# A change to a kernel

A Trainium2 kernel in Tile for eight cores. Each change is traced through the code before it is run; then its result is given, and at the end why.

## The inputs

From the reference program:

~~~python
kernel_name = 'mk_prb_d1_jaxref_r8_58dbd1'
~~~

The reference program's inputs, by name, type and shape, before any split over the cores:

~~~text
L0_attn_x: bfloat16 [16, 512, 128]
L0_attn_ln_g: bfloat16 [128]
L0_attn_ln_b: bfloat16 [128]
L0_attn_Wq: bfloat16 [128, 128]
L0_attn_bq: bfloat16 [128]
L0_attn_Wk: bfloat16 [128, 128]
L0_attn_bk: bfloat16 [128]
L0_attn_Wv: bfloat16 [128, 128]
L0_attn_bv: bfloat16 [128]
L0_ffn_router_w: bfloat16 [8, 128]
L0_ffn_expert_bias: bfloat16 [8]
L0_ffn_w1: bfloat16 [8, 256, 128]
L0_ffn_w3: bfloat16 [8, 256, 128]
L0_ffn_w2: bfloat16 [8, 128, 256]
L0_ffn_sw1: bfloat16 [2, 256, 128]
L0_ffn_sw3: bfloat16 [2, 256, 128]
L0_ffn_sw2: bfloat16 [2, 128, 256]
~~~

## The kernel

This version passes the check below. Parts that the changes do not touch are left out, as marked.

~~~python
import ml_dtypes
import numpy as np
from concourse import mybir
import concourse.bass as bass
F32 = mybir.dt.float32
BF = mybir.dt.bfloat16
I32 = mybir.dt.int32
U32 = mybir.dt.uint32
AF = mybir.ActivationFunctionType
ALU = mybir.AluOpType
AX = mybir.AxisListType
EPS = 1e-5
SHIFT = 60.0
SAFE_BOUND = 132.0
NT = 23
def input_shard_spec():
    return {"L0_attn_x": (("core_a", "core_b", "hbm"), None, None)}
def _consts():
    p = np.arange(128)
    ident = np.eye(128)
    blockones = (p[:, None] // 8 == np.arange(16)[None, :]).astype(np.float64)
    sel = np.zeros((128, 64))
# ... lines 23 to 25 left out
    before = (p[:, None] < p[None, :]).astype(np.float64)
    row = np.tile(p[None, :].astype(np.float64), (128, 1))
# ... lines 28 to 37 left out
    iota = np.tile(np.arange(8, dtype=np.float32)[None, :], (128, 1))
    e = np.arange(8)
    before8 = np.tile((e[None, :] < e[:, None]).astype(np.float32).reshape(1, 64), (128, 1))
    iota24 = np.tile(np.arange(24, dtype=np.float32)[None, :], (128, 1))
    fc = np.concatenate(
        [mk, iota, np.eye(128), spare, 1.0 - spare, before8, p[:, None], iota24], axis=1
    ).astype(np.float32)
    return bfc, fc
def kernel(tc, ins, outs):
# ... lines 47 to 52 left out
    xn_d = nc.dram_tensor("xn_dram", [1024, 128], BF)
    y_d = nc.dram_tensor("y_dram", [128 * NT, 128], F32)
    with tc.sbuf_pool(name="sb", bufs=1) as sb, tc.sbuf_pool(name="work", bufs=2) as wk, tc.sbuf_pool(
        name="pp", bufs=15
    ) as pp, tc.sbuf_pool(name="wp", bufs=4) as wpool, tc.sbuf_pool(name="gp", bufs=3) as gp, tc.psum_pool(name="psS", bufs=3) as psS, tc.psum_pool(name="psB", bufs=1) as psB:
        x_sb = sb.tile([128, 2, 4, 128], BF, name="x_sb")
        for b in range(2):
            nc.sync.dma_start(out=x_sb[:, b], in_=x[b].rearrange("(p j) d -> p j d", p=128))
        bfc = sb.tile([128, 976], BF, name="bfc")
        nc.scalar.dma_start(out=bfc[:, 0:208], in_=bfc_d[:, 0:208])
        fc = sb.tile([128, 237], F32, name="fc")
        ident, blk, sel = bfc[:, 0:128], bfc[:, 128:144], bfc[:, 144:208]
        before, row128 = bfc[:, 208:336], bfc[:, 336:464]
# ... lines 66 to 69 left out
        w1s = sb.tile([128, 4, 128], BF, name="w1s")
        w3s = sb.tile([128, 4, 128], BF, name="w3s")
        w2s = sb.tile([128, 2, 2, 128], BF, name="w2s")
        wcat = sb.tile([128, 3, 16, 128], BF, name="wcat")
        xg = sb.tile([128, 24, 128], BF, name="xg")
        w2r = xg[:, 0:16].rearrange("p (a e) d -> p a e d", a=2)
        wts = {}
        xrT = sb.tile([128, 2, 512], BF, name="xrT")
        wqkv = sb.tile([128, 3, 128], BF, name="wqkv")
        def tload(dst, src):
            nc.sync.dma_start(out=dst, in_=src, transpose=True)
# ... lines 81 to 86 left out
        def late_loads():
            tload(wcat[:, 0].rearrange("p t h -> p (t h)"), ins["L0_ffn_w1"].rearrange("e h d -> (e h) d"))
            tload(wcat[:, 1].rearrange("p t h -> p (t h)"), ins["L0_ffn_w3"].rearrange("e h d -> (e h) d"))
            tload(w2r.rearrange("p a e d -> p a (e d)"), ins["L0_ffn_w2"].rearrange("e d h -> (e d) h"))
            for a in range(2):
                nc.sync.dma_start(out=wcat[:, 2].rearrange("p (e a) d -> p a e d", a=2)[:, a], in_=w2r[:, a])
            nc.sync.dma_start(out=bfc[:, 464:976], in_=bfc_d[:, 464:976])
        def small_loads():
            tload(w3s[:].rearrange("p t h -> p (t h)"), ins["L0_ffn_sw3"].rearrange("e h d -> (e h) d"))
            tload(w2s[:].rearrange("p a e d -> p a (e d)"), ins["L0_ffn_sw2"].rearrange("e d h -> (e d) h"))
        vecs = sb.tile([128, 3], BF, name="vecs")
        for i, n in enumerate(("L0_attn_ln_g", "L0_attn_ln_b", "L0_attn_bq")):
            nc.gpsimd.dma_start(out=vecs[:, i : i + 1], in_=ins[n][:].rearrange("(p o) -> p o", o=1))
        bv = sb.tile([128, 128], BF, name="bv")
# ... lines 101 to 103 left out
        rw_n = sb.tile([8, 128], BF, name="rw_n")
        nc.gpsimd.dma_start(out=rw_n[:], in_=ins["L0_ffn_router_w"][:, :])
        eb = sb.tile([128, 8], BF, name="eb")
# ... lines 107 to 109 left out
        epsc = sb.tile([128, 1], F32, name="epsc")
        nc.vector.memset(epsc[:, 0:1], EPS)
        onesb = sb.tile([128, 128], BF, name="onesb")
        nc.vector.memset(onesb[:], 1.0)
        kg = sb.tile([128, 4, 2, 512], BF, name="kg")
        vp = sb.tile([128, 2, 4, 16, 32], BF, name="vp")
        def clear_v(b, eng):
            eng.memset(vp[:, b].rearrange("p k h c -> p (k h c)").bitcast(F32), 0.0)
            eng.memset(vp[:, b, :, :, 8:9], 1.0)
        clear_v(0, nc.vector)
        warm = sb.tile([128, 2], F32, name="warm")
        nc.scalar.activation(warm[:, 0:1], epsc[:, 0:1], AF.Sqrt)
        bc = lambda ap, sh: ap.to_broadcast(sh)
        mv = sb.tile([128, 2, 4, 2], F32, name="mv")
        rs = sb.tile([128, 2, 2, 4], F32, name="rs")
        xn = sb.tile([128, 2, 4, 128], BF, name="xn")
        xb = sb.tile([128, 2, 4, 128], BF, name="xb")
        xnT = sb.tile([128, 2, 512], BF, name="xnT")
        xaT = sb.tile([128, 2, 512], BF, name="xaT")
        sts = sb.tile([128, 2, 4, 6], F32, name="sts")
        def stat(b, j):
            nc.vector.bn_stats(sts[:, b, j], x_sb[:, b, j])
        def aggr(b, j):
            nc.vector.bn_aggr(mv[:, b, j], sts[:, b, j])
        ve = sb.tile([128, 2, 2, 4], F32, name="ve")
        mhalf = sb.tile([128, 8], F32, name="mhalf")
        nc.vector.memset(mhalf[:], -0.5)
        def var_eps(b, kind):
            if kind:
                nc.vector.tensor_scalar(ve[:, b, 1], mv[:, b, :, 1], 1.0 + EPS, EPS * EPS, ALU.mult, ALU.add)
            else:
                nc.vector.tensor_scalar(ve[:, b, 0], mv[:, b, :, 1], EPS, None, ALU.add)
        def rstd_pow(out_, in_):
            nc.gpsimd.tensor_tensor(out_, in_, mhalf[:, 0 : in_.shape[1]], ALU.pow)
        nmr = sb.tile([128, 2, 4], F32, name="nmr")
        def norm_rows(b, kind, js=range(4)):
            dst = (xn, xb)[kind]
            for j in js:
                rstd = rs[:, b, kind, j : j + 1]
                if b == 0:
                    nc.vector.tensor_scalar(
                        dst[:, b, j], x_sb[:, b, j], mv[:, b, j, 0:1], rstd, ALU.subtract, ALU.mult
                    )
                else:
                    nc.gpsimd.tensor_scalar(
                        dst[:, b, j], x_sb[:, b, j], rstd, nmr[:, kind, j : j + 1], ALU.mult, ALU.add
                    )
        tps = {}
        def norm_t(b, kind, tag):
            tp = tps[b, kind] = bank(tag, BF, "tp")
            for j in range(4):
                nc.tensor.transpose(tp[:, j * 128 : j * 128 + 128], (xn, xb)[kind][:, b, j], ident)
        def norm_evac(b, kind):
            if kind == 0:
                if b == 0:
                    nc.scalar.activation(xnT[:, b], tps[b, 0][:], AF.Copy)
                else:
                    nc.vector.tensor_copy(xnT[:, b], tps[b, 0][:])
            else:
                nc.vector.tensor_scalar(xaT[:, b], tps[b, 1][:], vecs[:, 0:1], vecs[:, 1:2], ALU.mult, ALU.add)
        def bank(tag, dtype=F32, name="bk"):
            return (psS if tag == "S" else psB).tile([128, 512], dtype, name=name, tag=tag)
        scr = sb.tile([128, 2048], BF, name="scr")
        ggs = sb.tile([128, 2, 4, 512], BF, name="ggs")
        th = scr[:].bitcast(F32).rearrange("p (a t) -> p a t", a=2)
        opened = []
        def open_gate(dst, hp, w):
            nc.scalar.activation(th[:, :, 0:w], hp[:, :, 0:w], AF.Tanh, scale=0.5)
            opened.append((dst, hp, w))
        def shut_gate():
            for dst, hp, w in opened:
                nc.vector.scalar_tensor_tensor(dst, th[:, :, 0:w], 1.0, hp[:, :, 0:w], ALU.add, ALU.mult)
            opened.clear()
        def shared_h1(b, pair):
            hp = psS.tile([128, 2, 512], F32, name="hp", tag="S")
            u = 2 * pair
            for i in range(2):
                nc.tensor.matmul(hp[:, i], lhsT=w1s[:, u + i], rhs=xnT[:, b], start=True, stop=True)
            if b == 0:
                nc.scalar.activation(ggs[:, b, u : u + 2], hp[:], AF.Silu)
            else:
                open_gate(ggs[:, b, u : u + 2], hp, 512)
        def shared_h3(b, u, tag):
            h3 = bank(tag, name="h3")
            nc.tensor.matmul(h3[:], lhsT=w3s[:, u], rhs=xnT[:, b], start=True, stop=True)
            nc.vector.tensor_tensor(ggs[:, b, u], h3[:], ggs[:, b, u], ALU.mult)
        base = sb.tile([128, 2, 4, 128], F32, name="base")
        def shared_w2(b, tag, qts=range(4)):
            fp = bank(tag, name="fp")
            for qt in qts:
                for u in range(4):
                    nc.tensor.matmul(
                        fp[:, qt * 128 : qt * 128 + 128],
                        lhsT=ggs[:, b, u, qt * 128 : qt * 128 + 128],
                        rhs=w2s[:, u % 2, u // 2],
                        start=(u == 0),
                        stop=(u == 3),
                    )
            bv_ = base[:, b].rearrange("p q d -> p (q d)")
            xv = x_sb[:, b].rearrange("p q d -> p (q d)")
            if b == 0:
                nc.vector.tensor_tensor(bv_, fp[:], xv, ALU.add)
            else:
                nc.vector.scalar_tensor_tensor(bv_, fp[:], 0.5, xv, ALU.mult, ALU.add)
        idx = sb.tile([128, 24], U32, name="idx")
        s_u = sb.tile([128, 2, 8], U32, name="s_u")
        wch = sb.tile([128, 2, 8], F32, name="wch")
        ek = sb.tile([1, 24], I32, name="ek")
        xgT, ggr = {}, {}
        gg1 = sb.tile([128, 2, 512], BF, name="gg1")
        ysb = sb.tile([128, 512], F32, name="ysb")
        yg = wcat[:, 0:2].rearrange("p m u d -> p (m u d)").bitcast(F32).rearrange("p (t c d) -> p t c d", t=8, c=2)
        def tiles(g):
            return range(4 * g, min(4 * g + 4, NT))
        def dispatch(g):
            for k in tiles(g):
                nc.gpsimd.indirect_dma_start(
                    out=xg[:, k],
                    out_offset=None,
                    in_=xn_d[:, :],
                    in_offset=bass.IndirectOffsetOnAxis(ap=idx[:, k : k + 1], axis=0),
                )
        def fetch(g):
            wts[g] = wpool.tile([128, 4, 3, 2, 128], BF, name="wt")
            for i, k in enumerate(tiles(g)):
                v = nc.values_load(
                    ek[0:1, k : k + 1],
                    engines=[mybir.EngineType.SP],
                    min_val=0,
                    max_val=14,
                    skip_runtime_bounds_check_because="clamped to 7 and doubled when computed",
                )
                nc.sync.dma_start(out=wts[g][:, i], in_=wcat[:, :, bass.ds(v, 2)])
        def turn(g):
            n = len(tiles(g))
            xgT[g] = gp.tile([128, 4, 128], BF, name="xgT")
            nc.sync.dma_start(
                out=xgT[g][:, 0:n], in_=xg[:, 4 * g : 4 * g + n].rearrange("p a d -> p (a d)"), transpose=True
            )
        def routed_h1(g):
            hp = psS.tile([128, 2, 512], F32, name="hp", tag="S")
            w = 128 * len(tiles(g))
            for h in range(2):
                for i, k in enumerate(tiles(g)):
                    nc.tensor.matmul(
                        hp[:, h, 128 * i : 128 * i + 128],
                        lhsT=wts[g][:, i, 0, h],
                        rhs=xgT[g][:, i],
                        start=True,
                        stop=True,
                    )
            ggr[g] = gg1
            open_gate(ggr[g][:, :, 0:w], hp, w)
        def routed_h3(g, h, tag):
            h3 = bank(tag, name="h3")
            w = 128 * len(tiles(g))
            for i, k in enumerate(tiles(g)):
                nc.tensor.matmul(
                    h3[:, 128 * i : 128 * i + 128], lhsT=wts[g][:, i, 1, h], rhs=xgT[g][:, i], start=True, stop=True
                )
            nc.vector.tensor_tensor(ggr[g][:, h, 0:w], h3[:, 0:w], ggr[g][:, h, 0:w], ALU.mult)
        def routed_w2(g, tag):
            yp = bank(tag, name="y")
            n = len(tiles(g))
            for i, k in enumerate(tiles(g)):
                for h in range(2):
                    nc.tensor.matmul(
                        yp[:, 128 * i : 128 * i + 128],
                        lhsT=ggr[g][:, h, 128 * i : 128 * i + 128],
                        rhs=wts[g][:, i, 2, h],
                        start=(h == 0),
                        stop=(h == 1),
                    )
            nc.vector.tensor_copy(ysb[:, 0 : 128 * n], yp[:, 0 : 128 * n])
            nc.sync.dma_start(
                out=y_d[512 * g : 512 * g + 128 * n, :].rearrange("(a p) d -> p a d", p=128),
                in_=ysb[:, 0 : 128 * n].rearrange("p (a d) -> p a d", d=128),
            )
        def collect(t):
            for c in range(2):
                nc.gpsimd.indirect_dma_start(
                    out=yg[:, t, c],
                    out_offset=None,
                    in_=y_d[:, :],
                    in_offset=bass.IndirectOffsetOnAxis(ap=s_u[:, c, t : t + 1], axis=0),
                )
        def combine(t):
            for c in range(2):
                bt = base[:, t // 4, t % 4]
                nc.vector.scalar_tensor_tensor(bt, yg[:, t, c], wch[:, c, t : t + 1], bt, ALU.mult, ALU.add)
        qT = sb.tile([128, 2, 512], BF, name="qT")
        qx = sb.tile([128, 3, 2, 512], BF, name="qx")
        kT = sb.tile([128, 2, 512], BF, name="kT")
        kc = sb.tile([128, 2, 512], BF, name="kc")
        nkb = sb.tile([128, 2], F32, name="nkb")
        def QG(g, b, cols, r):
            return qT[r, b, cols] if g == 0 else qx[r, g - 1, b, cols]
        ps = {}
        bqs = sb.tile([128, 1], F32, name="bqs")
        def q_part(b, tag):
            pq = bank(tag, name="pq")
            nc.tensor.matmul(pq[:], lhsT=wqkv[:, 0], rhs=xaT[:, b], start=True, stop=True)
            ps["q", b] = pq
        def q_evac(b):
            if b == 0:
                nc.scalar.activation(qT[:, b], ps["q", b][:], AF.Identity, bias=bqs[:], scale=8.0**-0.5)
            else:
                nc.vector.tensor_scalar(qT[:, b], ps["q", b][:], vecs[:, 2:3], 8.0**-0.5, ALU.add, ALU.mult)
        def q_copies(b):
            nc.sync.dma_start(out=qx[:, :, b], in_=qT[:, b].unsqueeze(1).to_broadcast([128, 3, 512]))
        def k_part(b, tag):
            pk = bank(tag, name="pk")
            nc.tensor.matmul(pk[:], lhsT=wqkv[:, 1], rhs=xaT[:, b], start=True, stop=True)
            ps["k", b] = pk
        def k_evac(b):
            nc.vector.tensor_scalar(
                kT[:, b], ps["k", b][:], 1.0, 0.0, ALU.mult, ALU.add, accum_out=nkb[:, b : b + 1]
            )
            nc.vector.tensor_scalar(nkb[:, b : b + 1], nkb[:, b : b + 1], -1.0 / 512, None, ALU.mult)
        def k_centre(b):
            eng = nc.vector
            eng.tensor_scalar(kc[:, b], kT[:, b], 1.0, nkb[:, b : b + 1], ALU.mult, ALU.add)
        def k_mask(b, gs):
            for g in gs:
                if b or g == 0:
                    nc.vector.tensor_scalar(
                        kg[:, g, b], kT[:, b], nkb[:, b : b + 1], kmask[:, g : g + 1], ALU.add, ALU.mult
                    )
                else:
                    nc.gpsimd.tensor_scalar(kg[:, g, b], kc[:, b], kmask[:, g : g + 1], 0.0, ALU.mult, ALU.add)
        def v_part(b, tag):
            pv = psB.tile([128, 4, 128], F32, name="pv", tag=tag)
            for kt in range(4):
                nc.tensor.matmul(
                    pv[:, kt], lhsT=xaT[:, b, kt * 128 : kt * 128 + 128], rhs=wqkv[:, 2], start=True, stop=True
                )
            ps["v", b] = pv
        def v_evac(b):
            nc.vector.tensor_tensor(
                vp[:, b, :, :, 0:8],
                ps["v", b][:].rearrange("p k (h d) -> p k h d", d=8),
                bc(bv[:].rearrange("p (h d) -> p h d", d=8).unsqueeze(1), [128, 4, 16, 8]),
                ALU.add,
            )
        rt = {}
        def router_a(tag):
            rp = bank(tag, BF, "rp")
            nc.tensor.transpose(rp[:, 0:8], rw_n[:], ident[0:8, 0:8])
            rt["rwT"] = sb.tile([128, 8], BF, name="rwT")
            nc.vector.tensor_copy(rt["rwT"][:], rp[:, 0:8])
        def router_mm(tag):
            rwT = rt["rwT"]
            lp = rt["lp"] = psB.tile([128, 9, 8], F32, name="lp", tag=tag)
            for t in range(8):
                lhs = xrT[:, t // 4].rearrange("d (p j) -> d j p", j=4)[:, t % 4]
                nc.tensor.matmul(lp[:, t], lhsT=lhs, rhs=rwT[:], start=True, stop=True)
            nc.tensor.matmul(lp[:, 8], lhsT=onesb[:], rhs=rwT[:], start=True, stop=True)
        def router_steps():
            lp = rt["lp"]
            S = [128, 8, 8]
            ls = sb.tile([128, 9, 8], F32, name="ls")
            nc.vector.tensor_copy(ls[:], lp[:])
            yield
            lg = sb.tile(S, F32, name="lg")
            t1 = sb.tile(S, F32, name="t1")
# ... lines 375 to 388 left out
            mx = sb.tile(S, F32, name="mx")
            ix = sb.tile(S, U32, name="ix")
            for t in range(8):
                nc.vector.max(mx[:, t], lg[:, t])
            yield
            df = rt["df"] = sb.tile([128, 8], F32, name="df")
# ... lines 395 to 398 left out
            oh = sb.tile([128, 2, 8, 8], F32, name="oh")
# ... lines 400 to 402 left out
            m = sb.tile([128, 64], BF, name="m")
            flat = lambda ap: ap.rearrange("p t e -> p (t e)")
            nc.vector.tensor_tensor(m[:], flat(oh[:, 0]), flat(oh[:, 1]), ALU.add)
            yield
            rk = bank(rt["tag"], name="rk")
            nc.tensor.matmul(rk[:, 64:72], lhsT=onesb[:], rhs=m[:, 0:8], start=True, stop=False, skip_group_check=True)
            for t in range(1, 8):
                nc.tensor.matmul(
                    rk[:, 64:72], lhsT=onesb[:], rhs=m[:, 8 * t : 8 * t + 8], start=False, stop=(t == 7),
                    skip_group_check=True,
                )
            nc.tensor.matmul(rk[:, 0:64], lhsT=before, rhs=m[:], start=True, stop=False, skip_group_check=True)
            for t in range(1, 8):
                nc.tensor.matmul(
                    rk[:, 8 * t : 64], lhsT=onesb[:], rhs=m[:, 0 : 64 - 8 * t], start=False, stop=(t == 7),
                    skip_group_check=True,
                )
            nq = sb.tile([128, 8], F32, name="nq")
            nc.vector.tensor_scalar(nq[:], rk[:, 64:72], 1.0 / 128, None, ALU.mult)
            yield
            c88 = sb.tile(S, F32, name="c88")
            nc.vector.tensor_tensor(c88[:], bc(iota8.unsqueeze(1), S), bc(nq[:].unsqueeze(2), S), ALU.is_lt)
            te = sb.tile([128, 8], F32, name="te")
            nc.vector.tensor_reduce(te[:], c88[:], op=ALU.add, axis=AX.X)
            yield
            b88 = before8.rearrange("p (e f) -> p e f", e=8)
            nc.vector.tensor_tensor(c88[:], b88, bc(te[:].unsqueeze(1), S), ALU.mult)
            tb = sb.tile([128, 8], F32, name="tb")
            nc.vector.tensor_reduce(tb[:], c88[:], op=ALU.add, axis=AX.X)
            yield
            sl = sb.tile(S, F32, name="sl")
# ... lines 434 to 441 left out
            sf = sb.tile([128, 16], F32, name="sf")
            nc.vector.tensor_reduce(sf[:], oh[:].rearrange("p c t e -> p (c t) e"), op=ALU.add, axis=AX.X)
            yield
            su = s_u[:].rearrange("p c t -> p (c t)")
            nc.vector.tensor_copy(su, sf[:])
            au = sb.tile([128, 16], U32, name="au")
            nc.vector.tensor_scalar(au[:], su, 7, None, ALU.logical_shift_right)
            af = sb.tile([128, 16], F32, name="af")
            nc.vector.tensor_copy(af[:], au[:])
            bf = sb.tile([128, 16], F32, name="bf")
            nc.vector.scalar_tensor_tensor(bf[:], af[:], -128.0, sf[:], ALU.mult, ALU.add)
            yield
            oa = sb.tile([128, 2, 8, 24], BF, name="oa")
            A = [128, 16, 24]
            oa3 = oa[:].rearrange("p c t a -> p (c t) a")
            nc.vector.tensor_tensor(oa3, bc(iota24.unsqueeze(1), A), bc(af[:].unsqueeze(2), A), ALU.is_equal)
            pa = sb.tile([128, 16, 2, 24], BF, name="pa")
# ... lines 459 to 465 left out
            for i in range(16):
                eng = nc.vector if i < 11 else nc.gpsimd
                eng.tensor_scalar(ob[:, i], row128, bf[:, i : i + 1], None, ALU.is_equal)
            yield
            ik = bank(rt["tag"], name="ik")
            for i in range(16):
                nc.tensor.matmul(
# ... lines 473 to 478 left out
            ee = sb.tile([1, 8], F32, name="ee")
            nc.vector.tensor_tensor(ee[:], tb[0:1], te[0:1], ALU.add)
            ce = sb.tile([1, 24, 8], F32, name="ce")
            E8 = [1, 24, 8]
            nc.vector.tensor_tensor(ce[:], bc(ee[:].unsqueeze(1), E8), bc(iota24[0:1].unsqueeze(2), E8), ALU.is_le)
            ef = sb.tile([1, 24], F32, name="ef")
            nc.vector.tensor_reduce(ef[:], ce[:], op=ALU.add, axis=AX.X)
            nc.vector.tensor_scalar(ek[:], ef[:], 7.0, 2.0, ALU.min, ALU.mult)
            ih = sb.tile([128, 24], F32, name="ih")
# ... lines 488 to 490 left out
        def router_th():
            th = rt["th"] = sb.tile([128, 8], F32, name="th")
            nc.scalar.activation(th[:], rt["df"][:], AF.Tanh, scale=0.5)
        def router_weights():
            th = rt["th"]
            nc.vector.tensor_scalar(wch[:, 0], th[:], 0.25, 0.25, ALU.mult, ALU.add)
            nc.vector.tensor_scalar(wch[:, 1], th[:], -0.25, 0.25, ALU.mult, ALU.add)
        yall = sb.tile([128, 2, 4, 4, 4, 8], F32, name="yall")
        flag = sb.tile([1, 2], I32, name="flag")
        sq = scr[:, 0:1024].rearrange("p (i t) -> p i t", i=2)
        bd = {}
        def squares(b):
            eng = nc.vector if b else nc.gpsimd
            eng.tensor_tensor(sq[:, 0], qT[:, b], qT[:, b], ALU.mult)
            nc.vector.tensor_tensor(sq[:, 1], kc[:, b], kc[:, b], ALU.mult)
        def bound_mm(tag):
            np_ = bank(tag, name="np")[:, 0:128].rearrange("p (t i h) -> p t i h", t=4, i=2)
            for t in range(4):
                for i in range(2):
                    nc.tensor.matmul(
                        np_[:, t, i], lhsT=sq[:, i, t * 128 : t * 128 + 128], rhs=blk, start=True, stop=True
                    )
            bd["np"] = np_
        def bound_a():
            bd["nm"] = wk.tile([128, 32], F32, name="nm")
            nc.vector.tensor_reduce(bd["nm"][:], bd["np"].rearrange("p t i h -> p (i h) t"), op=ALU.max, axis=AX.X)
        def bound_b(tag):
            tp = bank(tag, name="nmT")[0:32, 0:128]
            nc.tensor.transpose(tp, bd["nm"][:], identf)
            bd["cm"] = wk.tile([32, 1], F32, name="cm32")
            nc.vector.tensor_reduce(bd["cm"][:], tp, op=ALU.max, axis=AX.X)
        def bound_c(tag, b):
            rp = bank(tag, name="rowp")[0:1, 0:32]
            nc.tensor.matmul(rp, lhsT=bd["cm"][:], rhs=identf[0:32, 0:32], start=True, stop=True)
            row = wk.tile([1, 32], F32, name="row")
            nc.vector.tensor_copy(row[:], rp)
            nc.vector.tensor_tensor(row[:, 0:16], row[:, 0:16], row[:, 16:32], ALU.mult)
            bm = wk.tile([1, 1], F32, name="bm")
            nc.vector.tensor_reduce(bm[:], row[:, 0:16], op=ALU.max, axis=AX.X)
            nc.vector.tensor_scalar(flag[:, b : b + 1], bm[:], SAFE_BOUND * SAFE_BOUND, None, ALU.is_le)
        cmx = sb.tile([128, 4, 16], F32, name="cmx")
        cmb = sb.tile([128, 4, 16], BF, name="cmb")
        cmt = sb.tile([16, 4, 128], BF, name="cmt")
        def true_max(b):
            for h in range(16):
                j, g = h // 4, h % 4
                r = slice(32 * j, 32 * j + 32)
                for qp in range(2):
                    s2 = psS.tile([128, 2, 512], F32, name="s2", tag="S")
                    for i in range(2):
                        q0 = (2 * qp + i) * 128
                        nc.tensor.matmul(
                            s2[:, i], lhsT=QG(g, b, slice(q0, q0 + 128), r), rhs=kg[r, g, b], start=True, stop=True
                        )
                    nc.vector.tensor_reduce(cmx[:, 2 * qp : 2 * qp + 2, h], s2[:], op=ALU.max, axis=AX.X)
            nc.vector.tensor_scalar(cmb[:], cmx[:], -1.0, SHIFT, ALU.mult, ALU.add)
            cp = psS.tile([16, 4, 128], BF, name="cmp", tag="S")
            for qt in range(4):
                nc.tensor.transpose(cp[:, qt], cmb[:, qt], ident)
            nc.vector.tensor_copy(cmt[:], cp[:])
            for g in range(4):
                nc.vector.tensor_scalar(kg[:, g, b], kg[:, g, b], spare[:, g : g + 1], None, ALU.add)
                pl = bank("S", name="pl")
                nc.tensor.matmul(
                    pl[:], lhsT=place[0:16, g], rhs=cmt[:].rearrange("h q t -> h (q t)"), start=True, stop=True
                )
                qd = qT[:, b] if g == 0 else qx[:, g - 1, b]
                nc.vector.scalar_tensor_tensor(qd, qd, kept[:, g : g + 1], pl[:], ALU.mult, ALU.add)
        outt = sb.tile([128, 2, 4, 4, 4, 8], BF, name="outt")
        ptiles, avt = {}, {}
        groups = [(b, qh, g) for b in range(2) for qh in range(2) for g in range(4)]
        def halves(G, kp):
            i = G - 12
            return i // 2, 2 * (i % 2) + kp
        def scores_half(G, kp, split):
            qp, g = halves(G, kp)
            ss = [psS.tile([128, 2, 4, 2, 64], F32, name="s", tag="S") for _ in range(2)]
            for jps in ((1,), (0,)) if split else ((0, 1),):
                for kt in range(4):
                    for jp in jps:
                        for j in (2 * jp, 2 * jp + 1):
                            r = slice(32 * j, 32 * j + 32)
                            nc.tensor.matmul(
                                ss[j // 2][:, j % 2, kt],
                                lhsT=kg[r, g, 1, kt * 128 : kt * 128 + 128],
                                rhs=QG(g, 1, slice(256, 512), r).rearrange("r (q p) -> r q p", q=2)[
                                    :, :, 64 * qp : 64 * qp + 64
                                ],
                                start=True,
                                stop=True,
                            )
                for jp in jps:
                    p = ptiles[G, kp, jp] = pp.tile([128, 2, 4, 128], BF, name="p")
                    nc.scalar.activation(p[:], ss[jp][:].rearrange("k j t q p -> k j t (q p)"), AF.Exp, bias=-SHIFT)
        def scores(G, kp, split=False, redo=False):
            b, qh, g = groups[G]
            if G >= 12:
                scores_half(G, kp, split)
                return
            ss = [psS.tile([128, 2, 2, 256], F32, name="s", tag="S") for _ in range(2)]
            for jps in ((1,), (0,)) if split else ((0, 1),):
                for k2 in range(2):
                    kt = 2 * kp + k2
                    for jp in jps:
                        for j in (2 * jp, 2 * jp + 1):
                            r = slice(32 * j, 32 * j + 32)
                            nc.tensor.matmul(
                                ss[j // 2][:, j % 2, k2],
                                lhsT=kg[r, g, b, kt * 128 : kt * 128 + 128],
                                rhs=QG(g, b, slice(qh * 256, qh * 256 + 256), r),
                                start=True,
                                stop=True,
                            )
                for jp in jps:
                    if not redo:
                        ptiles[G, kp, jp] = pp.tile([128, 2, 2, 256], BF, name="p")
                    nc.scalar.activation(ptiles[G, kp, jp][:], ss[jp][:], AF.Exp, bias=-SHIFT)
        def weighted(G, kp, jps=(0, 1)):
            b, qh, g = groups[G]
            if kp == 0 and 0 in jps:
                avt[G] = psB.tile([128, 512], F32, name="av", tag="m0")
            av = avt[G]
            if G >= 12:
                g = halves(G, kp)[1]
                for kt in range(4):
                    for jp in jps:
                        for i in range(2):
                            j = 2 * jp + i
                            nc.tensor.matmul(
                                av[32 * j : 32 * j + 32, 128 * kp : 128 * kp + 128],
                                lhsT=vp[:, 1, kt, 4 * j + g],
                                rhs=ptiles[G, kp, jp][:, i, kt],
                                start=(kt == 0),
                                stop=(kt == 3),
                                skip_group_check=True,
                            )
                return
            for k2 in range(2):
                kt = 2 * kp + k2
                for jp in jps:
                    for i in range(2):
                        j = 2 * jp + i
                        nc.tensor.matmul(
                            av[32 * j : 32 * j + 32, 0:256],
                            lhsT=vp[:, b, kt, 4 * j + g],
                            rhs=ptiles[G, kp, jp][:, i, k2],
                            start=(kt == 0),
                            stop=(kt == 3),
                            skip_group_check=True,
                        )
        avss = {}
        def av_evac(G, cols=slice(0, 256)):
            avss[G] = wk.tile([128, 256], BF, name="avs")
            nc.vector.tensor_copy(avss[G][:, cols], avt[G][:, cols])
        def finish_half(G, tag, kps=(0, 1)):
            qp, g = halves(G, kps[0])
            n = len(kps)
            r = slice(64 * qp, 64 * qp + 64)
            ypb = psB.tile([128, 512], F32, name="yp", tag=tag)
            yp = ypb[r, 0 : 128 * n].rearrange("p (k q c) -> p k q c", k=n, q=2)
            for i, kp in enumerate(kps):
                for q in range(2):
                    c = 128 * kp + 64 * q
                    nc.tensor.matmul(yp[:, i, q], lhsT=avss[G][:, c : c + 64], rhs=sel, start=True, stop=True)
            normalize(ypb, r, g, n)
        def normalize(ypb, r, g, n, between=None):
            yp = ypb[r, 0 : 128 * n].rearrange("p (k j c) -> p k j c", k=n, c=16)
            rc = wk.tile([128, 2, 8], F32, name="rch")
            nc.vector.reciprocal(rc[r, 0:n], yp[:, :, :, 8])
            if between:
                between()
            nc.vector.tensor_tensor(
                yall[r, 1, 2:4].rearrange("p q j g d -> p g (q j) d")[:, g : g + n],
                yp[:, :, :, 0:8],
                bc(rc[r, 0:n].unsqueeze(3), [r.stop - r.start, n, 8, 8]),
                ALU.mult,
            )
        def weighted_direct(ypb, kp, jp):
            for q in range(2):
                for j in (2 * jp, 2 * jp + 1):
                    c = 64 * q + 16 * j
                    for kt in range(4):
                        nc.tensor.matmul(
                            ypb[64:128, c : c + 16],
                            lhsT=ptiles[15, kp, jp][:, j % 2, kt, 64 * q : 64 * q + 64],
                            rhs=vp[:, 1, kt, 4 * j + 2 + kp, 0:16],
                            start=(kt == 0),
                            stop=(kt == 3),
                        )
        def finish(G, tag="m1"):
            if G >= 12:
                finish_half(G, tag)
                return
            b, qh, g = groups[G]
            avs = avss.pop(G)
            ypb = psB.tile([128, 512], F32, name="yp", tag=tag)
            yp = ypb[:, 0:128].rearrange("p (q j c) -> p q j c", q=2, j=4)
            for q in range(2):
                nc.tensor.matmul(
                    yp[:, q].rearrange("p j c -> p (j c)"),
                    lhsT=avs[:, q * 128 : q * 128 + 128],
                    rhs=sel,
                    start=True,
                    stop=True,
                )
            rc = wk.tile([128, 2, 4], F32, name="rc")
            nc.vector.reciprocal(rc[:], yp[:, :, :, 8])
            qs = slice(2 * qh, 2 * qh + 2)
            nc.vector.tensor_tensor(
                yall[:, b, qs, :, g], yp[:, :, :, 0:8], bc(rc[:].unsqueeze(3), [128, 2, 4, 8]), ALU.mult
            )
        def last_add(qp, g0, g1):
            r = slice(64 * qp, 64 * qp + 64)
            merge = lambda ap: ap[r, 1, 2:4].rearrange("p q j g d -> p (q j) (g d)")[:, :, 8 * g0 : 8 * g1]
            nc.vector.tensor_tensor(
                merge(outt),
                merge(yall),
                base[r, 1, 2:4].rearrange("p q (j e) -> p (q j) e", j=4)[:, :, 8 * g0 : 8 * g1],
                ALU.add,
            )
        every = sb.tile([128, 4, 8, 256], BF, name="every")
        def send(c, r=slice(0, 128)):
            b, qh = c // 2, c % 2
            qs = slice(2 * qh, 2 * qh + 2)
            src = outt[r, b, qs].rearrange("p q j g d -> p (q j g d)")
            if c < 3:
                nc.vector.tensor_tensor(
                    src,
                    yall[:, b, qs].rearrange("p q j g d -> p (q j g d)"),
                    base[:, b, qs].rearrange("p q d -> p (q d)"),
                    ALU.add,
                )
            got = every[r, c]
            name = "s%d_%d" % (c, r.start)
            with tc.collective(replica_groups=[list(range(8))], shared_outs=[got], sems=1, stream=name) as cc:
                (recv,) = cc.sems
                inc = cc.remote_dma_broadcast_einops(got, src, remote_sem=recv, repeat="R p f -> S p R f")
                cc.wait_inc(recv, inc, acquire=[got])
            ov = out.rearrange("(r b) (p h f) d -> b h p r (f d)", b=2, p=128, h=2)[b, qh, r]
            half = ov.shape[0] // 2
            for h in (slice(0, half), slice(half, 2 * half)):
                nc.sync.dma_start(out=ov[h], in_=got[h])
        def send_last():
            rs_ = [slice(64, 88), slice(88, 128)]
            src = [outt[r, 1, 2:4].rearrange("p q j g d -> p (q j g d)") for r in rs_]
            got = [every[r, 3] for r in rs_]
# ... lines 737 to 746 left out
        E = mybir.EngineType
        A, B = "m0", "m1"
        with tc.manual_schedule(engines={E.PE, E.Activation, E.DVE, E.Pool, E.SP}):
            def keep_warm(n, pool, tag):
                wm = pool.tile([128, 512], F32, name="wm", tag=tag)
                for i in range(n):
                    nc.tensor.matmul(
                        wm[:].rearrange("p (a c) -> p a c", a=4),
                        lhsT=onesb[:],
                        rhs=onesb[:].unsqueeze(1).to_broadcast([128, 4, 128]),
                        start=True,
                        stop=True,
                    )
            keep_warm(10, psS, "S")
            clear_v(1, nc.gpsimd)
            stat(0, 0)
# ... lines 763 to 773 left out
            norm_rows(0, 1)
            norm_t(0, 1, A)
            norm_rows(0, 0)
            norm_t(0, 0, B)
            norm_evac(0, 1)
            norm_evac(0, 0)
            nc.vector.tensor_scalar(bqs[:], vecs[:, 2:3], 8.0**-0.5, None, ALU.mult)
            k_part(0, A)
            q_part(0, "S")
            q_evac(0)
            k_evac(0)
            q_copies(0)
            k_mask(0, (0,))
            small_loads()
            nc.sync.dma_start(out=xn_d[0:512, :].rearrange("(j p) d -> p j d", p=128), in_=xn[:, 0])
# ... lines 789 to 792 left out
            squares(0)
            k_mask(0, (1,))
            stat(1, 1)
            stat(1, 2)
# ... lines 797 to 803 left out
            rstd_pow(merged(rs, 1), merged(ve, 1))
            scores(0, 0)
            router_a(B)
            bound_mm(A)
            bound_a()
            router_mm(B)
            bound_b(A)
            rt["tag"] = B
            R = router_steps()
            step = lambda: next(R)
            step()
            bound_c(A, 0)
            step()
            scores(0, 1)
            nc.vector.scalar_tensor_tensor(
                nmr[:], rs[:, 1], -1.0, bc(mv[:, 1, :, 0].unsqueeze(1), [128, 2, 4]), ALU.mult, ALU.mult
            )
            step()
            step()
            norm_rows(1, 0)
            nc.sync.dma_start(out=xn_d[512:1024, :].rearrange("(j p) d -> p j d", p=128), in_=xn[:, 1])
            k_mask(0, (2, 3))
            norm_rows(1, 1)
            step()
            v_part(0, A)
            step()
            step()
            scores(1, 0)
            step()
            v_evac(0)
            step()
            step()
            scores(1, 1)
            router_th()
            def redo_if_unsafe(b, spec):
                v = nc.values_load(flag[0:1, b : b + 1], min_val=0, max_val=1)
                with tc.If(v == 0):
                    true_max(b)
                    for G in spec:
                        for kp in range(2):
                            scores(G, kp, redo=True)
            redo_if_unsafe(0, (0, 1))
            def av(G):
                weighted(G, 0)
                weighted(G, 1)
                av_evac(G)
            h1_at = {5: (0,), 6: (1,), 7: (2,), 8: (3,), 9: (4,), 10: (5,)}
            late = False
            for G in range(2, 16):
                now = h1_at.get(G - 1, ())
                before_ = h1_at.get(G - 2, ())
                scores(G, 0)
                if G == 2:
                    step()
                    step()
                    step()
                    step()
                    av(0)
                elif G == 3:
                    step()
                    finish(0)
                    dispatch(0)
                    fetch(0)
                    dispatch(1)
                    router_weights()
                else:
                    finish(G - 2)
                for gg in before_:
                    routed_w2(gg, A)
                if G == 5:
                    bound_c(A, 1)
                    k_mask(1, (2, 3))
                if G == 14:
                    shared_w2(1, A)
                if G == 12:
                    for t in range(8):
                        collect(t)
                shut_gate()
                if G == 15:
                    for t in (6, 7):
                        combine(t)
                    last_add(0, 0, 4)
                    send(3, slice(0, 64))
                av(G - 1)
                scores(G, 1, split=late)
                late = False
                for gg in now:
                    routed_h3(gg, 0, B)
                    routed_h3(gg, 1, A)
                if G == 5:
                    redo_if_unsafe(1, ())
                for gg in h1_at.get(G, ()):
                    routed_h1(gg)
                    late = True
                if G == 2:
                    step()
                if G == 3:
                    finish(1)
                    norm_t(1, 1, B)
                    norm_evac(1, 1)
                    k_part(1, A)
                    k_evac(1)
                    q_part(1, B)
                    q_evac(1)
                    q_copies(1)
                    turn(0)
                    fetch(1)
                    turn(1)
                    for gg in range(2, 6):
                        dispatch(gg)
                if G == 4:
                    k_centre(1)
                    squares(1)
                    shared_h3(0, 0, A)
                    shared_h3(0, 1, B)
                    bound_mm(A)
                    bound_a()
                    fetch(2)
                    turn(2)
                    fetch(3)
                    k_mask(1, (0, 1))
                    bound_b(B)
                if G == 5:
                    shared_h3(0, 2, A)
                    shared_h3(0, 3, B)
                if G == 6:
                    turn(3)
                    v_part(1, B)
                    v_evac(1)
                if G == 7:
                    fetch(4)
                    turn(4)
                    norm_t(1, 0, B)
                    norm_evac(1, 0)
                if G == 8:
                    fetch(5)
                    turn(5)
                    shared_w2(0, B)
                if G in (11, 12):
                    shared_h1(1, G - 11)
                    late = True
                if G in (12, 13):
                    shared_h3(1, 2 * (G - 12), B)
                    shared_h3(1, 2 * (G - 12) + 1, A)
                if G == 13:
                    combine(0)
                    combine(1)
                    send(0)
                    combine(2)
                    combine(3)
                    send(1)
                if G == 14:
                    combine(4)
                    combine(5)
                    send(2)
            last = slice(64, 128)
            yp2 = psB.tile([128, 512], F32, name="yp2", tag=B)
            weighted_direct(yp2, 0, 0)
            weighted_direct(yp2, 0, 1)
            finish_half(14, A)
            yp3 = psS.tile([128, 512], F32, name="yp3", tag="S")
            weighted_direct(yp3, 1, 0)
            weighted_direct(yp3, 1, 1)
            normalize(yp2, last, 2, 1, between=lambda: last_add(1, 0, 2))
            normalize(yp3, last, 3, 1, between=lambda: last_add(1, 2, 3))
            last_add(1, 3, 4)
            send_last()
~~~

## The check

Each version is built for the chip and then run in the instruction-level simulator with its race detector on. The run must end, and the outputs must be finite and agree with the reference within bounds. A version can fail by a data race, a semaphore race, a deadlock, NaN or inf, wrong values, a read of memory that it has not written, or a refusal by the build. The simulator fills memory that was never written with NaN and refuses most reads of bytes that still belong to an earlier tile. Tile gives a tile its slot at its first write; tiles of one tag take their slots in the order in which the code first writes them, while other ready work may be reordered; a deadlock over slots is found when the kernel is built.

## Change 1, to the kernel above

~~~diff
--- before.py
+++ after.py
@@ -535,22 +535,20 @@
             for h in range(16):
                 j, g = h // 4, h % 4
                 r = slice(32 * j, 32 * j + 32)
-                for qp in range(2):
-                    s2 = psS.tile([128, 2, 512], F32, name="s2", tag="S")
-                    for i in range(2):
-                        q0 = (2 * qp + i) * 128
-                        nc.tensor.matmul(
-                            s2[:, i], lhsT=QG(g, b, slice(q0, q0 + 128), r), rhs=kg[r, g, b], start=True, stop=True
-                        )
-                    nc.vector.tensor_reduce(cmx[:, 2 * qp : 2 * qp + 2, h], s2[:], op=ALU.max, axis=AX.X)
+                for qt in range(4):
+                    s2 = bank("m0", name="s2")
+                    nc.tensor.matmul(
+                        s2[:], lhsT=QG(g, b, slice(128 * qt, 128 * qt + 128), r), rhs=kg[r, g, b], start=True, stop=True
+                    )
+                    nc.vector.tensor_reduce(cmx[:, qt, h : h + 1], s2[:], op=ALU.max, axis=AX.X)
             nc.vector.tensor_scalar(cmb[:], cmx[:], -1.0, SHIFT, ALU.mult, ALU.add)
-            cp = psS.tile([16, 4, 128], BF, name="cmp", tag="S")
+            cp = bank("m0", BF, "cmp")[0:16, :].rearrange("h (q t) -> h q t", q=4)
             for qt in range(4):
                 nc.tensor.transpose(cp[:, qt], cmb[:, qt], ident)
-            nc.vector.tensor_copy(cmt[:], cp[:])
+            nc.vector.tensor_copy(cmt[:], cp)
             for g in range(4):
                 nc.vector.tensor_scalar(kg[:, g, b], kg[:, g, b], spare[:, g : g + 1], None, ALU.add)
-                pl = bank("S", name="pl")
+                pl = bank("m0", name="pl")
                 nc.tensor.matmul(
                     pl[:], lhsT=place[0:16, g], rhs=cmt[:].rearrange("h q t -> h (q t)"), start=True, stop=True
                 )
@@ -582,7 +580,23 @@
                 for jp in jps:
                     p = ptiles[G, kp, jp] = pp.tile([128, 2, 4, 128], BF, name="p")
                     nc.scalar.activation(p[:], ss[jp][:].rearrange("k j t q p -> k j t (q p)"), AF.Exp, bias=-SHIFT)
-        def scores(G, kp, split=False, redo=False):
+        def redo_scores(G, kp):
+            b, qh, g = groups[G]
+            for j in range(4):
+                r = slice(32 * j, 32 * j + 32)
+                s1 = bank("m0", name="s1")
+                for k2 in range(2):
+                    kt = 2 * kp + k2
+                    nc.tensor.matmul(
+                        s1[:, 256 * k2 : 256 * k2 + 256],
+                        lhsT=kg[r, g, b, kt * 128 : kt * 128 + 128],
+                        rhs=QG(g, b, slice(qh * 256, qh * 256 + 256), r),
+                        start=True,
+                        stop=True,
+                    )
+                p = ptiles[G, kp, j // 2][:, j % 2].rearrange("k t q -> k (t q)")
+                nc.scalar.activation(p, s1[:], AF.Exp, bias=-SHIFT)
+        def scores(G, kp, split=False):
             b, qh, g = groups[G]
             if G >= 12:
                 scores_half(G, kp, split)
@@ -602,8 +616,7 @@
                                 stop=True,
                             )
                 for jp in jps:
-                    if not redo:
-                        ptiles[G, kp, jp] = pp.tile([128, 2, 2, 256], BF, name="p")
+                    ptiles[G, kp, jp] = pp.tile([128, 2, 2, 256], BF, name="p")
                     nc.scalar.activation(ptiles[G, kp, jp][:], ss[jp][:], AF.Exp, bias=-SHIFT)
         def weighted(G, kp, jps=(0, 1)):
             b, qh, g = groups[G]
@@ -841,121 +854,120 @@
                     true_max(b)
                     for G in spec:
                         for kp in range(2):
-                            scores(G, kp, redo=True)
+                            redo_scores(G, kp)
             redo_if_unsafe(0, (0, 1))
             def av(G):
                 weighted(G, 0)
                 weighted(G, 1)
                 av_evac(G)
-            h1_at = {5: (0,), 6: (1,), 7: (2,), 8: (3,), 9: (4,), 10: (5,)}
+            h1_at = {5: 0, 6: 1, 7: 2, 8: 3, 9: 4, 10: 5}
+            h3_at = {G + 1: g for G, g in h1_at.items()}
+            w2_at = {G + 2: g for G, g in h1_at.items()}
             late = False
             for G in range(2, 16):
-                now = h1_at.get(G - 1, ())
-                before_ = h1_at.get(G - 2, ())
                 scores(G, 0)
                 if G == 2:
                     step()
                     step()
                     step()
+                    av(0)
                     step()
-                    av(0)
-                elif G == 3:
                     step()
-                    finish(0)
-                    dispatch(0)
-                    fetch(0)
-                    dispatch(1)
+                else:
+                    if G == 3:
+                        step()
+                        finish(1, A)
+                        dispatch(0)
+                        fetch(0)
+                        dispatch(1)
+                    av(G - 1)
+                if G == 3:
+                    norm_t(1, 1, B)
+                    norm_evac(1, 1)
                     router_weights()
-                else:
-                    finish(G - 2)
-                for gg in before_:
-                    routed_w2(gg, A)
+                if G == 4:
+                    q_part(1, B)
+                    q_evac(1)
+                    q_copies(1)
+                    for gg in range(2, 6):
+                        dispatch(gg)
+                    turn(0)
+                    fetch(1)
+                    turn(1)
+                    fetch(2)
+                    turn(2)
                 if G == 5:
-                    bound_c(A, 1)
-                    k_mask(1, (2, 3))
+                    bound_b(B)
+                    fetch(3)
+                if G == 6:
+                    norm_t(1, 0, B)
+                    norm_evac(1, 0)
+                if G == 7:
+                    turn(3)
+                if G in w2_at:
+                    routed_w2(w2_at[G], B)
                 if G == 14:
-                    shared_w2(1, A)
+                    shared_w2(0, B)
+                if G == 15:
+                    shared_w2(1, B)
+                shut_gate()
                 if G == 12:
                     for t in range(8):
                         collect(t)
-                shut_gate()
-                if G == 15:
-                    for t in (6, 7):
-                        combine(t)
-                    last_add(0, 0, 4)
-                    send(3, slice(0, 64))
-                av(G - 1)
                 scores(G, 1, split=late)
                 late = False
-                for gg in now:
-                    routed_h3(gg, 0, B)
-                    routed_h3(gg, 1, A)
-                if G == 5:
-                    redo_if_unsafe(1, ())
-                for gg in h1_at.get(G, ()):
-                    routed_h1(gg)
-                    late = True
                 if G == 2:
-                    step()
+                    av(1)
+                    finish(0, A)
+                elif G < 15:
+                    finish(G - 1, A)
                 if G == 3:
-                    finish(1)
-                    norm_t(1, 1, B)
-                    norm_evac(1, 1)
-                    k_part(1, A)
+                    k_part(1, B)
                     k_evac(1)
-                    q_part(1, B)
-                    q_evac(1)
-                    q_copies(1)
-                    turn(0)
-                    fetch(1)
-                    turn(1)
-                    for gg in range(2, 6):
-                        dispatch(gg)
                 if G == 4:
                     k_centre(1)
                     squares(1)
-                    shared_h3(0, 0, A)
-                    shared_h3(0, 1, B)
-                    bound_mm(A)
+                    bound_mm(B)
                     bound_a()
-                    fetch(2)
-                    turn(2)
-                    fetch(3)
+                if G == 5:
                     k_mask(1, (0, 1))
-                    bound_b(B)
-                if G == 5:
-                    shared_h3(0, 2, A)
-                    shared_h3(0, 3, B)
+                    bound_c(B, 1)
                 if G == 6:
-                    turn(3)
-                    v_part(1, B)
+                    v_part(1, A)
                     v_evac(1)
+                    k_mask(1, (2, 3))
                 if G == 7:
-                    fetch(4)
-                    turn(4)
-                    norm_t(1, 0, B)
-                    norm_evac(1, 0)
-                if G == 8:
-                    fetch(5)
-                    turn(5)
-                    shared_w2(0, B)
+                    redo_if_unsafe(1, ())
+                if G in h3_at:
+                    routed_h3(h3_at[G], 0, B)
+                    routed_h3(h3_at[G], 1, B)
+                if G in (7, 8):
+                    fetch(G - 3)
+                    turn(G - 3)
+                if G in h1_at:
+                    routed_h1(h1_at[G])
+                    late = True
                 if G in (11, 12):
                     shared_h1(1, G - 11)
                     late = True
-                if G in (12, 13):
-                    shared_h3(1, 2 * (G - 12), B)
-                    shared_h3(1, 2 * (G - 12) + 1, A)
-                if G == 13:
+                for b, u in {3: (), 4: (), 12: ((0, 0), (0, 1), (1, 0)), 13: ((0, 2), (0, 3), (1, 1)),
+                             14: ((1, 2), (1, 3))}.get(G, ()):
+                    shared_h3(b, u, B)
+                if G == 14:
                     combine(0)
                     combine(1)
                     send(0)
                     combine(2)
                     combine(3)
                     send(1)
-                if G == 14:
+                if G == 15:
                     combine(4)
                     combine(5)
                     send(2)
+                    combine(6)
+                    combine(7)
+                    last_add(0, 0, 4)
+                    send(3, slice(0, 64))
             last = slice(64, 128)
             yp2 = psB.tile([128, 512], F32, name="yp2", tag=B)
             weighted_direct(yp2, 0, 0)
~~~

### Trace

1. Hunks in order.
 - `true_max`: `s2` becomes one-bank `bank("m0")` tiles, one per `qt`. `cp` becomes `bank("m0", BF, "cmp")[0:16, :]`, and `pl` moves to m0.
 - New `redo_scores`: m0 tile `s1`, rewriting `ptiles[G, kp, jp]` in place. `scores` loses `redo`.
 - `redo_if_unsafe` calls `redo_scores`.
 - Main loop: `h1_at` holds ints; `h3_at` and `w2_at` are new. `finish` uses tag A and runs one trip earlier. `norm_t`, `q_part`, `k_part`, `bound_*`, `v_part`, `turn`, `fetch`, `shared_h3`, `shared_w2`, `combine`, `send` and the second redo move, most with tag B.

2. PSUM space. `psS` has three slots of `[128, 2, 512]` F32, two banks each, so six banks. `psB` has tags m0 and m1 with one bank each. 6 + 2 = 8 banks. Every new tile is at most `[128, 512]` F32, which is 2 KiB. The total is unchanged.

3. `true_max` shapes. `s2[:]` is `[128, 512]`; lhsT is `[32, 128]` and rhs `kg[r, g, b]` is `[32, 512]`, both starting at partition 32j. The reduction over X gives `[128, 1]` into `cmx[:, qt, h : h + 1]`. With h 0..15 and qt 0..3, all 64 columns are filled before `cmb`. `cp` is `[16, 4, 128]` BF, and the transpose of `cmb[:, qt]` (`[128, 16]`) gives `[16, 128]`, with dtype matching its input. `tensor_copy(cmt[:], cp)` takes an access pattern, as `cp` already is one. Legal.

4. Can m0 deadlock inside the If? Each m0 tile is written by PE and read by the next DVE or ACT instruction in code order; the following tile's matmul needs only that reader. For the first redo, the last m0 tile before it is `v_part(0, A)`, read by `v_evac(0)`, already issued. For the second (G=7) it is `finish(6, A)`, read by its own `reciprocal` and multiply. No m0 tile is open across either block.

5. `redo_scores`. For j, `s1` columns 0:256 and 256:512 receive k2 = 0 and 1. The target `ptiles[G, kp, j // 2][:, j % 2]` is `[128, 2, 256]`, flattened to 512 in the same (t q) order. The original layout is `ss[j // 2][:, j % 2, k2]`, so indices match. Two `start=True` groups share a bank, but nothing accumulates after either; clearing bits does not clear data, as the Trainium skill's PSUM page states. The tiles exist: `scores(0, ·)` and `scores(1, ·)` precede the block, and `av(0)` comes after it.

6. Router steps (partly left out). Ten calls before the loop are unchanged. Before: 4 + 1 in G=2 and 1 in G=3. After: 3 + 2 in G=2 and 1 in G=3. Still six, so the generator is at the same point when `dispatch(0)` and `fetch(0)` run. Does anything take m1 while `rk` or `ik` may be live? In G=2 only `av(0)`, `av(1)` and `finish(0, A)` intervene, all on m0. The first other m1 use is `norm_t(1, 1, B)` in G=3, after the last `step()`.

7. `av` and `finish`. G=2: `av(0)`, `av(1)`, `finish(0, A)`. G=3: `finish(1, A)`, `av(2)`, `finish(2, A)`. G=8: `av(7)`, `finish(7)`. G=14: `av(13)`, `finish(13)`. G=15: `av(14)`, with `finish_half(14, A)` after the loop. Each group occurs once. The `avs` tag has two slots: 0 and 1 are live together, and tile 2 is written after `finish(0)` has read. On m0 each `av` tile is evacuated before the `yp` tile is written, and `yp` is normalized before the next `av`. PE order and DVE order agree, so there is no cycle.

8. `psS` with an open gate. `hp` is opened at the end of G-1; `scores(G, 0)` takes the other two slots. `shut_gate()` now comes after `av(G - 1)` and `routed_w2`, but still before `scores(G, 1)`. The intervening work uses `psB` only. Could DVE wait on work queued behind `scores(G, 1)`? `av_evac` waits for `weighted(G - 1)`, whose exps were issued in G-1; `routed_w2` waits for m1, read earlier. No.

9. Routed pipeline. `h1_at` 5..10, `h3_at` 6..11, `w2_at` 7..12. For g=0: h1 in G=5, gate shut and h3 in G=6, w2 in G=7 before `shut_gate` overwrites `gg1` for g=1. Last: g=5 h1 in G=10, w2 in G=12, with `collect` later in G=12. The single `gg1` is never overwritten early in code.

10. Slots for fetch and turn. `gp` has 3: turns 0, 1, 2 in G=4. `turn(3)` in G=7 reuses xgT 0, last read by `routed_h3(0)` in G=6. `turn(4)` in G=7 follows `routed_h3(1)` in that trip; `turn(5)` in G=8 follows `routed_h3(2)`. `wpool` has 4: `fetch(4)` in G=7 needs `routed_w2(0)`, earlier in G=7; `fetch(5)` in G=8 needs `routed_w2(1)`, earlier in G=8. `turn(2)` waits for `dispatch(2)` on Pool, issued earlier in G=4. Each wait points backward.

11. Batch 1 preparation. `norm_evac(1, 1)` writes `xaT` in G=3, then `k_part(1, B)`; q in G=4, then `k_centre`, `squares`, `bound_mm(B)`. `bound_b(B)` and `bound_c(B, 1)` follow in G=5. `k_mask` covers 0,1 in G=5 and 2,3 in G=6; `v_part(1, A)` in G=6. The redo in G=7 has flag, `kg`, `qT` and `qx` complete and precedes `scores(8, 0)`. `squares` uses `scr`, which `th` aliases; `bound_mm` in G=4 reads it before `open_gate` in G=5.

12. Shared experts. `norm_evac(1, 0)` in G=6 precedes `shared_h1(1, ·)` in G=11 and 12. ggs of b=1, u 0,1 is shut in G=12, u 2,3 in G=13. h3 on (1,0) in 12, (1,1) in 13, (1,2) and (1,3) in 14: each after its gate. b=0 units are multiplied in 12 and 13, so all eight (b, u) pairs occur once. `shared_w2(0, B)` in G=14 and `shared_w2(1, B)` in G=15 follow their last h3. The loop rebinds `b`, but the printed helpers take `b` as a parameter or assign it themselves.

13. Outputs. `base[:, 0]` is written in G=14 before `combine(0..3)`, `send(0)` and `send(1)`; groups 0..7 were finished by G=8. `base[:, 1]` is written in G=15 before `combine(4..7)`. `send(2)` needs groups 8..11, done in G=12. `last_add(0, 0, 4)` needs groups 12 and 13 (qp 0), finished in G=13 and G=14. The upper half follows the loop, after `combine(6)` and `combine(7)`. `yg` aliases `wcat[:, 0:2]`, whose last reader is `fetch(5)` in G=8, before `collect` in G=12. Collective order stays 0, 1, 2, 3; `send_last` is partly unseen and untouched. Transposes end in G=8, ahead of the sends.

14. Weighing. No fault was found on values, slots or first writes. The riskiest new access is the m0 traffic inside the If, with a single slot; it closes because `finish(6, A)` and `v_evac(0)` leave m0 drained and each inner tile has its reader next. The forecast is a pass, with residual risk in slot handling around the conditional block.

Verdict before the run: it passes the check (chance of passing: 85 in 100).

### Result

The version passed the check.

## Why change 1 passed

A near version deadlocked:

~~~text
concourse.bass_interp.DeadlockException: Deadlock detected!
Tile xgT_1413 (needed by I-1414, InstDmaTransposeAnt from kernel.py::246) is waiting for a slot of tag 'xgT' (without tag= or offset=, a tile's tag is its name) of pool 'gp' (bufs=3); all of that tag's slots are held by xgT_1090, xgT_1109, xgT_1362.
If the tiles on a line above must be live at the same time, raise bufs= for their tag or give some of them another tag.
Core 0, ins I-1420, InstTensorLoad from kernel.py::852 deadlocked waiting for instruction I-1414, InstDmaTransposeAnt from kernel.py::246 to start in instruction I-1420
[cut]
~~~

From that version to this one:

~~~diff
--- before.py
+++ after.py
@@ -938,13 +938,11 @@
                     k_mask(1, (2, 3))
                 if G == 7:
-                    fetch(4)
-                    turn(4)
                     redo_if_unsafe(1, ())
-                if G == 8:
-                    fetch(5)
-                    turn(5)
                 if G in h3_at:
                     routed_h3(h3_at[G], 0, B)
                     routed_h3(h3_at[G], 1, B)
+                if G in (7, 8):
+                    fetch(G - 3)
+                    turn(G - 3)
                 if G in h1_at:
                     routed_h1(h1_at[G])
~~~

The weak point is the three-slot pool `gp` beside the redo moved to G=7. In G=4 `turn(0)`, `turn(1)` and `turn(2)` fill it, and `turn(3)` in G=7 takes the slot of tile 0, last read by `routed_h3(0)` in G=6. `turn(4)` needs the slot of tile 1, whose last reader is `routed_h3(1)`, in G=7 itself. This version calls `routed_h3(h3_at[G], 0, B)` and `routed_h3(h3_at[G], 1, B)` before `if G in (7, 8):`, so the slot comes free.

The near version issued `turn(4)` first, then `redo_if_unsafe(1, ())`, then those reads. The message says xgT_1413, for transpose I-1414, waits while xgT_1090, xgT_1109 and xgT_1362 hold all slots: likely tiles 4, 1, 2 and 3. I-1420, an InstTensorLoad from line 852, is the redo's `nc.values_load(flag[0:1, b : b + 1], ...)`, two lines above the `true_max(b)` that the last hunk of change 1 puts at line 854; it waits for I-1414 to start. The reads that free tile 1 stand behind that conditional in the code, which closes the circle.

Rule: under `manual_schedule`, where the tiles of a tag with `bufs=3` are last read in order, tile n+3 must not be needed by an instruction for which a block waits, if that block holds back the last read of tile n. It comes from the message and the code's order. In the starting kernel `routed_h3(1)` preceded `turn(4)` and the second redo stood in G=5. Whether `turn(5)` before `routed_h3(2)` in G=8 would also fail was not run.

On a chip. No chip run of this version is shown, and a pass in the simulator leaves that open.

The trace in hindsight. The forecast was right. Step 10 decided it: it counted three `gp` slots and noted that "`turn(4)` in G=7 follows `routed_h3(1)` in that trip". It did not connect this with the redo, and step 14 named m0 inside the conditional as the riskiest access, while the near version broke on `gp`.

Step 1 is false in "runs one trip earlier" as a general claim: `finish(1)` is in G=3 before and after; groups 0 and 2 to 13 move one trip earlier, and `finish_half(14, A)` stays after the loop.

The pass settles for the build the slot doubts, those on m0 included. Steps 6 and 13 rested partly on left-out lines of `router_steps` and `send_last`.

To carry over. When a conditional block or a tile's first write is moved in a hand-scheduled loop, check for each tag with N slots that the last read of tile n is issued before the first write of tile n+N, and above all where a conditional block stands between the two.
